# A change to a kernel

A Trainium2 kernel in raw Bass. Each change is traced through the code before it is run; then its result is given, and at the end why.

## The inputs

From the reference program:

~~~python
kernel_name = 'mk_seq_preln_d1_jaxref_r4_368b89'
~~~

The reference program's inputs, by name, type and shape:

~~~text
L0_attn_hidden_states: float32 [16, 1024, 256]
L0_attn_in_proj_w: float32 [1024, 256]
L0_attn_conv_w: float32 [512, 4]
L0_attn_conv_b: float32 [512]
L0_attn_x_proj_w: float32 [96, 512]
L0_attn_dt_proj_w: float32 [512, 64]
L0_attn_dt_proj_b: float32 [512]
L0_attn_A_log: float32 [512, 16]
L0_attn_D: float32 [512]
L0_attn_out_proj_w: float32 [256, 512]
L0_ffn_ln1_weight: float32 [256]
L0_ffn_ln1_bias: float32 [256]
L0_ffn_ln2_weight: float32 [256]
L0_ffn_ln2_bias: float32 [256]
L0_ffn_qkv_weight: float32 [512, 256]
L0_ffn_proj_weight: float32 [256, 256]
L0_ffn_router_weight: float32 [256, 8]
L0_ffn_moe_w1: float32 [8, 256, 1024]
L0_ffn_moe_w2: float32 [8, 1024, 256]
~~~

## The kernel

This version passes the check below. Parts that the changes do not touch are left out, as marked.

~~~python
from contextlib import ExitStack
import concourse.bass as bass
from concourse import mybir
F32 = mybir.dt.float32
BF16 = mybir.dt.bfloat16
I32 = mybir.dt.int32
ALU = mybir.AluOpType
ACT = mybir.ActivationFunctionType
AXX = mybir.AxisListType.X
P = 128
S, L, H = 16, 1024, 256
TOKENS = S * L
DI, NS, R, TAPS = 512, 16, 64, 4
CH = DI // P
KH = H // P
T = 512
TB = T // P
HALVES = L // T
EPS = 1e-5
# ... lines 20 to 26 stand in the diff
    def sb(self, name, shape, dtype=F32):
        return self.ctx.enter_context(self.nc.sbuf_tensor(self.prefix + name, shape, dtype))
    def ps(self, name, shape, dtype=F32):
        return self.ctx.enter_context(self.nc.psum_tensor(self.prefix + name, shape, dtype))
    def sem(self, name):
        return self.ctx.enter_context(self.nc.semaphore(self.prefix + name))
def count(block, per_block, done):
    b, half = block
    return b * (HALVES * per_block) + (half * per_block + done)
def wait(eng, sem, value):
    if isinstance(value, int) and value <= 0:
        return
    eng.wait_ge(sem, value)
def wait_apart(eng, sem, value, passed):
    if isinstance(value, int) and value <= 0:
# ... lines 42 to 48 stand in the diff
    POSITIONS = UNITS * PC
    RING = 4
    POOL_UNITS = [u for u in range(UNITS) if u % 5 in (1, 3)]
# ... lines 52 to 61 stand in the diff
            REST, REST, ("dt", 0, 1), ("out", 0, 4), ("dt", 1, 1), ("out", 1, 4), ("dt", 2, 1), REST, ("dt", 3, 1),
            REST, REST, ("z", 0, KH), ("z", 1, KH), ("z", 2, KH), ("z", 3, KH), REST, REST, REST, REST]
# ... lines 64 to 72 left out
    for kind, i, n in SIDE:
# ... lines 74 to 96 left out
    with ExitStack() as ctx:
        al = Allocator(nc, ctx, "m_")
        sb, sem = al.sb, al.sem
# ... lines 100 to 108 left out
        ident = sb("ident", [P, P])
# ... lines 110 to 135 left out
        h = sb("h", [P, RING, PC, T])
# ... lines 137 to 150 stand in the diff
        act_passed = sem("act_passed")
        x_loaded = sem("x_loaded")
# ... lines 153 to 179 left out
        summed = sem("summed")
# ... lines 181 to 188 stand in the diff
        def after(q):
            return (q[0], q[1] + 1) if q[1] < HALVES - 1 else (q[0] + 1, 0)
# ... lines 191 to 206 left out
        def _(sp):
            def wait_then(sem_, value):
                wait_apart(sp, sem_, value, sp_passed)
            def load_x(q):
                if not first(q):
                    wait_then(ln_done, count(q, 1, 0))
                sp.dma_start(xin[:], x_blocks[q[0], q[1]]).then_inc(x_loaded, 16)
# ... lines 214 to 219 left out
            def store_rows(q):
                wait_then(prep_taken, count(q, PREPS, prep_done("dbl", 0)))
                sp.dma_start(rows_bc[q[1], 0], dbl[96:96 + NS, q[1]]).then_inc(rows_stored, 16)
                sp.dma_start(rows_bc[q[1], 1], dbl[R:R + NS, q[1]]).then_inc(rows_stored, 16)
            def load_b(q, u):
# ... lines 225 to 227 left out
                sp.dma_start(bb[:, u % RING], rows_bc[q[1], 0, u % NS].partition_broadcast(P)).then_inc(b_loaded[u % RING], 16)
            def load_c(q, k):
# ... lines 230 to 234 left out
                sp.dma_start(cb[:, k % 2], rows_bc[q[1], 1, POOL_UNITS[k] % NS].partition_broadcast(P)).then_inc(c_loaded[k % 2], 16)
            load_x((0, 0))
            for dst, src in ((w_in[:], w["in_T"].rearrange("(k p) e -> p k e", p=P)),
# ... lines 238 to 242 left out
                sp.dma_start(dst, src).then_inc(s_weights, 16)
            sp.wait_ge(s_const, 7)
            w_xT = w["x_T"].rearrange("(c p) e -> p c e", p=P)
# ... lines 246 to 252 stand in the diff
            def body(b, last):
                for half in range(HALVES):
                    q = (b, half)
                    ends = last and half == HALVES - 1
                    for u in range(UNITS):
                        if u + RING - 1 < UNITS or not ends:
                            load_b(*unit_at(q, u + RING - 1))
                        to, later = unit_at(q, u + 2)
                        if later in POOL_UNITS and not (ends and to is not q):
                            load_c(to, POOL_UNITS.index(later))
                        if first(q) and u + 1 in POOL_UNITS and u == 0:
                            load_c(q, 0)
                        if u == 0 and not last:
# ... lines 266 to 273 stand in the diff
                            store_result(before(q))
            sequences(sp, body)
            g = (S - 1, HALVES - 1)
# ... lines 277 to 287 stand in the diff
            nc.gpsimd.memset(ident[:], 0.0).then_inc(s_const, 1)
# ... lines 289 to 292 left out
            nc.gpsimd.affine_select(out=ident[:], in_=ident[:], compare_op=ALU.not_equal, fill=1.0,
                                    base=0, pattern=[[-1, P]], channel_multiplier=1).then_inc(s_const, 1)
            for part, row in enumerate((0, 32, 64)):
                pool.wait_ge(s_const, 8 + part)
                nc.gpsimd.affine_select(out=pick[:], in_=pick[:], compare_op=ALU.not_equal, fill=1.0,
                                        base=-row, pattern=[[-1, NS], [0, P]], channel_multiplier=1).then_inc(s_const, 1)
            def inverse_deviation(q):
                wait(pool, stats_done, count(q, 2, 2))
                wait(pool, ln_done, count(q, 1, 0))
                nc.gpsimd.tensor_tensor(rstd[:], moments[:, :, 1], eps[:], ALU.add).then_inc(rstd_done, 1)
                nc.gpsimd.tensor_tensor(shift[:], moments[:, :, 0], minus_one[:], ALU.mult).then_inc(rstd_done, 1)
# ... lines 304 to 306 left out
                nc.gpsimd.tensor_tensor(shift[:], shift[:], rstd[:], ALU.mult).then_inc(rstd_done, 1)
            def du_part(q, part):
                cs = slice(part * PC, (part + 1) * PC)
                wait(pool, delta_done, count(q, CH, (part + 1) * PC))
                nc.gpsimd.tensor_tensor(du[:, q[1], cs], delta[:, q[1], cs], xc[:, q[1], cs], ALU.mult).then_inc(du_done, 1)
# ... lines 312 to 335 left out
            def body(b, last):
                for half in range(HALVES):
                    q = (b, half)
                    ends = last and half == HALVES - 1
                    for u in range(UNITS):
                        if u in DU_AT and not ends:
                            du_part(after(q), DU_AT.index(u))
                        if u + 2 < UNITS or not ends:
                            make_dbu(*unit_at(q, u + 2))
                        to, earlier = unit_at(q, u - 1)
                        if earlier in POOL_UNITS and not (first(q) and u == 0):
                            weigh_state(to, earlier)
                        if u == STATS_AT // PC + 2 and not last:
                            inverse_deviation(after(after(q)))
# ... lines 350 to 456 left out
            def body(b, last):
                for half in range(HALVES):
                    scan_block((b, half), last and half == HALVES - 1, not last)
# ... lines 460 to 564 left out
            def body(b, last):
                for half in range(HALVES):
                    scan_block((b, half), last and half == HALVES - 1, not last)
# ... lines 568 to 576 left out
        def _(pe):
# ... lines 578 to 653 left out
            def sum_unit(q, u):
# ... lines 655 to 666 left out
                ins.then_inc(summed, 1)
# ... lines 668 to 684 left out
            def body(b, last):
                for half in range(HALVES):
                    scan_block((b, half), last and half == HALVES - 1)
# ... lines 688 to 691 left out
            for k, (kind, i) in enumerate(out_uses):
# ... lines 693 to 699 stand in the diff
    PAIR = HEADS // KV
    GROUPS = PLACES // GL
    SP2 = S // GROUPS
    ITEMS = BLOCKS * GROUPS
    COLS = GL * PAIR * S
    SEGS = COLS // S
    X_RING, RES_RING, SIDE_BANKS = 4, 3, 4
# ... lines 707 to 711 left out
    RESIDUAL, PROJ, STATS2, NORM2, ROUTER = 21, 22, 23, 24, 26
    STEPS = ITEMS + ROUTER
    def items(step, lag):
        k = step - lag
        return (k,) if 0 <= k < ITEMS else ()
    side_order = []
    for step in range(STEPS):
        for kind, lag in (("router", ROUTER), ("norm", FRONT), ("proj", PROJ), ("q", FRONT), ("kv", FRONT),
                          ("back", TURN_BACK), ("norm2", NORM2)):
            side_order += [(kind, k) for k in items(step, lag)]
    side_index = {use: n for n, use in enumerate(side_order)}
    with ExitStack() as ctx:
        al = Allocator(nc, ctx, "a_")
        sb, sem = al.sb, al.sem
# ... lines 726 to 729 left out
        ident = sb("ident", [P, P])
# ... lines 731 to 734 left out
        one = sb("one", [P, SP2])
# ... lines 736 to 747 left out
        xT = sb("xT", [P, 2, KH, SP2 * P])
# ... lines 749 to 768 left out
        n2_sb = sb("n2", [P, 2, SP2, H])
# ... lines 770 to 775 left out
        s_w = sem("weights")
        s_const = sem("const")
        cleared = sem("cleared")
        x_loaded = [sem("x_loaded%d" % r) for r in range(X_RING)]
# ... lines 780 to 804 left out
        n2_done = sem("n2_done")
# ... lines 806 to 813 stand in the diff
        def group(k):
# ... lines 815 to 819 left out
        def turns(k, ring, n=1):
            return 16 * n * (k // ring + 1)
        @block.sync
        def _(sp):
            def load_x(k):
                b, s = part(k)
                wait(sp, n1_done, k - X_RING + 1)
                sp.dma_start(xa[:, k % X_RING], x1_b[b][:, s]).then_inc(x_loaded[k % X_RING], 16)
            def place_keys(k):
# ... lines 829 to 831 left out
                for g in range(KV):
                    rows = slice(g * HD, (g + 1) * HD)
                    sp.dma_start(kx[rows, k % 2, g], kT[rows, b % 2, l]).then_inc(k_placed[k % 2], 16)
# ... lines 835 to 876 left out
        def _(pool):
# ... lines 878 to 914 left out
            def inverse_deviation_2(k):
                wait(pool, stats2_done, 2 * k + 2)
                wait(pool, n2_done, k - 1)
                nc.gpsimd.tensor_tensor(rs2[:, k % 2], moments2[:, k % 2, :, 1], eps[:], ALU.add).then_inc(rs2_done, 1)
                pool.wait_ge(rs2_done, MADE_BY_POOL_2 * k + 1)
                nc.gpsimd.tensor_tensor(rs2[:, k % 2], rs2[:, k % 2], minus_half[:], ALU.pow).then_inc(rs2_done, 1)
            def place_values(k):
                wait(pool, v_turned, k + 1)
                wait(pool, out_made, k - 1)
                for g in range(KV):
                    rows = slice(g * S, (g + 1) * S)
# ... lines 926 to 937 stand in the diff
            act.wait_ge(s_const, 8)
            def normalise(k):
                wait(act, rs_done, MADE_BY_POOL * (k + 1))
                wait(act, norm_made, k - 1)
                for s in range(SP2):
                    ins = nc.scalar.activation(n1[:, k % 2, s], xa[:, k % X_RING, s], ACT.Identity,
                                               scale=rr[:, k % 2, s:s + 1], bias=shift_n[:, k % 2, s:s + 1])
# ... lines 945 to 953 left out
            def take_q(k):
# ... lines 955 to 958 left out
                nc.scalar.activation(qT[:, b % 2, :, s], bank, ACT.Copy, scale=HD ** -0.5).then_inc(q_taken, 1)
# ... lines 960 to 1109 left out
        def _(pe):
# ... lines 1111 to 1193 left out
            for step in range(STEPS):
# ... lines 1195 to 1209 left out
                for k in items(step, TURN_BACK):
# ... lines 1211 to 1220 stand in the diff
        raw = sb("raw", [P, B, S, E])
        prob = sb("prob", [P, TILES, E])
        best = [sb("best0", [P, TILES, E]), sb("best1", [P, TILES, E])]
        work = sb("work", [P, TILES, E])
        rank = sb("rank", [P, TILES, E])
        chosen = sb("chosen", [P, TILES, E])
        top = sb("top", [P, TOPK, TILES])
# ... lines 1228 to 1267 stand in the diff
                nc.tensor.matmul(within[:, part].rearrange("p t e -> p (t e)"), earlier[:],
                                 chosen[:, part].rearrange("p t e -> p (t e)"), start=True, stop=True)
                ins = nc.tensor.matmul(total[:, part].rearrange("p t e -> p (t e)"), ones[:],
                                       chosen[:, part].rearrange("p t e -> p (t e)"), start=True, stop=True)
            ins.then_inc(counted, 1)
        @block.vector
        def _(dve):
            n = [0]
            def after_last(ins):
                n[0] += 1
                ins.then_inc(step, 1)
                dve.wait_ge(step, n[0])
            def per_token(x):
                return x.unsqueeze(2).to_broadcast([P, TILES, E])
# ... lines 1282 to 1292 stand in the diff
            after_last(tt(prob[:], prob[:], per_token(line[:]), ALU.mult))
            for k in range(TOPK):
                after_last(nc.vector.reduce_max(top[:, k], prob[:], axis=AXX))
# ... lines 1296 to 1299 left out
                if k == 0:
                    after_last(nc.vector.scalar_tensor_tensor(out=prob[:], in0=best[0][:], scalar=-2.0, in1=prob[:],
                                                              op0=ALU.mult, op1=ALU.add))
            after_last(tt(chosen[:], best[0][:], best[1][:], ALU.add))
            after_last(tt(line[:], top[:, 0], top[:, 1], ALU.add))
# ... lines 1305 to 1316 stand in the diff
            after_last(tt(rank[:], rank[:], per_expert(first_slot[:]), ALU.add))
            for k in range(TOPK):
                after_last(tt(prob[:], best[k][:], work[:], ALU.mult))
# ... lines 1320 to 1595 stand in the diff
    from concourse.bass_utils import run_bass_kernel_spmd as _run
# ... lines 1597 to 1600 left out
    arrays = {
# ... lines 1602 to 1609 left out
        "qkv_T": qkv.transpose(1, 0, 2, 3).reshape(4 * P, H).T,
        "proj_T": proj.transpose(1, 0, 2, 3).reshape(2 * P, H),
# ... lines 1612 to 1624 stand in the diff
~~~

## The check

Each version is built for the chip and then run in the instruction-level simulator with its race detector on. The run must end, and the outputs must be finite and agree with the reference within bounds. A version can fail by a data race, a semaphore race, a deadlock, NaN or inf, wrong values, a read of memory that it has not written, or a refusal by the build. The simulator fills memory that was never written with NaN and refuses most reads of bytes that still belong to an earlier tile. The race detector takes semaphore waits and drains, with what follows from them, as order. Queue order serves between TensorE's matmuls and transposes, except in the row-tile case below; on another engine it does not order a compute instruction's write after an earlier compute instruction's read, whatever the distance. It also counts as data races, when nothing orders them, two engines on one PSUM bank and 32-partition quadrant, reads included; two matmuls from different row tiles of one tiling mode into one bank and quadrant; and two Pool instructions in which different Q7 cores both read or both write the same 16 partitions, the cores being counted from each operand's start partition. A wait on an engine's compute instruction covers its earlier compute instructions. Most reads of SBUF or PSUM bytes last written under another tensor's name are refused, padding included.

## Change 1, to the kernel above

~~~diff
--- before.py
+++ after.py
@@ -20,7 +20,9 @@
 HEADS, KV, HD = 16, 8, 16
 EXPERTS, TOPK, FFN = 8, 2, 1024
 CAP = 5120
-SLOTS = EXPERTS * CAP
+SB = 256
+NB = (TOKENS * TOPK + EXPERTS * (SB - 1)) // SB
+COLS = NB * SB // P
 class Allocator:
     def __init__(self, nc, ctx, prefix):
         self.nc, self.ctx, self.prefix = nc, ctx, prefix
@@ -42,7 +44,7 @@
         return
     eng.wait_ge(sem, value)
     eng.sem_inc(passed, 1)
-def mamba_stage(nc, x, w, x1, rows_bc, slot_rows, slot_out):
+def mamba_stage(nc, x, w, x1, rows_bc):
     PASSES, SIDE_BANKS = 2, 3
     PC = CH // PASSES
     UNITS = PASSES * NS
@@ -52,10 +54,6 @@
     VECTOR_UNITS = [u for u in range(UNITS) if u not in POOL_UNITS]
     PU, VU = len(POOL_UNITS), len(VECTOR_UNITS)
     GATE_AT = 4
-    ZEROS = 1296
-    CLEARED_AT = (6, 16)
-    ROWS_CLEARED = len(CLEARED_AT) * S * HALVES * P * ZEROS // H
-    assert SLOTS <= ROWS_CLEARED <= slot_rows.shape[0]
     REST = (None, 0, 1)
     SIDE = [("xnT", 0, 1), ("xnT", 1, 1), REST, ("x", 0, KH), ("x", 1, KH), REST, ("conv", 0, TAPS), ("x", 2, KH),
             ("conv", 1, TAPS), ("x", 3, KH), ("conv", 2, TAPS), REST, ("conv", 3, TAPS), REST, REST, ("dbl", 0, CH),
@@ -137,14 +135,12 @@
         prod = sb("prod", [P, RING, PC, T])
         h_end = sb("h_end", [P, UNITS, PC])
         xres = sb("xres", [P, TB, H])
-        zeros = sb("zeros", [P, ZEROS])
         decay = al.ps("decay", [P, PC, T])
         c_bank = al.ps("c_bank", [P, T])
         y_bank = al.ps("y_bank", [P, PC, T])
         side_bank = al.ps("side", [P, SIDE_BANKS, T])
         s_weights = sem("weights")
         s_const = sem("const")
-        cleared, dump_cleared = sem("cleared"), sem("dump_cleared")
         s_a = sem("a")
         s_diag = sem("diag")
         dve_passed, sp_passed = sem("dve_passed"), sem("sp_passed")
@@ -181,8 +177,6 @@
         end_saved = sem("end_saved")
         x_blocks = x.rearrange("s (h j p) m -> s h p j m", h=HALVES, p=P)
         x1_blocks = x1.rearrange("s (h j p) m -> s h p j m", h=HALVES, p=P)
-        cleared_rows = slot_rows[0:ROWS_CLEARED, :].rearrange("r m -> (r m)").rearrange(
-            "(s h n p z) -> s h n p z", h=HALVES, n=len(CLEARED_AT), p=P, z=ZEROS)
         block = ctx.enter_context(nc.Block())
         def before(q):
             return (q[0], q[1] - 1) if q[1] else (q[0] - 1, HALVES - 1)
@@ -246,7 +240,6 @@
             for col, src in ((0, slice(0, R)), (R, slice(R + NS, R + 2 * NS)), (96, slice(R, R + NS))):
                 sp.dma_start(w_x[:, :, col:col + src.stop - src.start], w_xT[:, :, src]).then_inc(s_weights, 16)
             load_x((0, 1))
-            sp.dma_start(slot_out[SLOTS:SLOTS + P, :], zeros[:, 0:H]).then_inc(dump_cleared, 16)
             store_rows((0, 0))
             for u in range(RING - 1):
                 load_b((0, 0), u)
@@ -266,8 +259,6 @@
                             load_x(after(after(q)))
                         if u == 1 and not first(q):
                             load_residual(before(q))
-                        if u in CLEARED_AT:
-                            sp.dma_start(cleared_rows[q[0], half, CLEARED_AT.index(u)], zeros[:]).then_inc(cleared, 16)
                         if u == STORE_ROWS_AT and not ends:
                             store_rows(after(q))
                         if u == UNITS - 3 and not first(q):
@@ -277,11 +268,8 @@
             load_residual(g)
             store_result(g)
             sp.wait_ge(x1_stored, 16 * S * HALVES)
-            sp.wait_ge(cleared, 16 * len(CLEARED_AT) * S * HALVES)
-            sp.wait_ge(dump_cleared, 16)
         @block.gpsimd
         def _(pool):
-            nc.gpsimd.memset(zeros[:], 0.0)
             nc.gpsimd.memset(minus_half[:], -0.5).then_inc(s_const, 1)
             nc.gpsimd.memset(minus_one[:], -1.0).then_inc(s_const, 1)
             nc.gpsimd.memset(eps[:], EPS).then_inc(s_const, 1)
@@ -693,7 +681,7 @@
                 wait(pe, out_taken, count(before(q), OUTS, OUTS))
                 for piece in range(4):
                     fill(q, kind, i, piece, 4)
-def attention_stage(nc, x1, w, base, n2, logits):
+def attention_stage(nc, x1, w, out, n2, logits):
     PLACES = P
     BLOCKS = L // PLACES
     GL = 16
@@ -806,8 +794,8 @@
         norm2_made, norm2_taken = sem("norm2_made"), sem("norm2_taken")
         router_made, router_taken = sem("router_made"), sem("router_taken")
         x1_b = x1.rearrange("s (b p) m -> b p s m", p=P)
-        base_b = base.rearrange("s (b p) m -> b p s m", p=P)
-        n2_b = n2.rearrange("s (b p) m -> b p s m", p=P)
+        base_b = out[0:TOKENS].rearrange("(s b p) m -> b p s m", s=S, p=P)
+        n2_b = n2.rearrange("(s b p) m -> b p s m", s=S, p=P)
         block = ctx.enter_context(nc.Block())
         def part(k):
             return k // GROUPS, slice(k % GROUPS * SP2, (k % GROUPS + 1) * SP2)
@@ -926,12 +914,12 @@
                     nc.gpsimd.dma_start(vbd[rows, k % 2, g], vtr[rows, k % 2, g % 2]).then_inc(v_placed[k % 2], 16)
             pool.wait_ge(s_const, 8)
             for step in range(STEPS):
+                for k in items(step, STATS2):
+                    inverse_deviation_2(k)
                 for k in items(step, STATS):
                     inverse_deviation(k)
                 for k in items(step, VDIAG):
                     place_values(k)
-                for k in items(step, STATS2):
-                    inverse_deviation_2(k)
         @block.scalar
         def _(act):
             act.wait_ge(s_w, 16 * 4)
@@ -1211,10 +1199,12 @@
                     turn_back(k)
                 for k in items(step, NORM2):
                     turn_norm("norm2", k, n2_sb, n2_done, norm2_made)
-def routing_stage(nc, logits, slot_of, weight_of):
+def routing_stage(nc, logits, info, weight_row):
     TILES = TOKENS // P
     B = L // P
     E = EXPERTS
+    STEPS = CAP // SB
+    SCATTERS_OPEN = 16
     with ExitStack() as ctx:
         al = Allocator(nc, ctx, "r_")
         sb, sem = al.sb, al.sem
@@ -1228,40 +1218,81 @@
         line = sb("line", [P, TILES])
         kept = sb("kept", [P, TOPK, TILES])
         slot_f = sb("slot_f", [P, TOPK, TILES])
+        place = sb("place", [P, TOPK, TILES])
+        slot_of = sb("slot_of", [P, TOPK, TILES], I32)
+        entry = sb("entry", [P, TOPK, TILES, 2])
+        token_i = sb("token_i", [P, TILES], I32)
+        empty_i = sb("empty_i", [P, SB // P], I32)
+        empty_f = sb("empty_f", [P, SB // P])
+        empty = sb("empty", [P, COLS, 2])
         desc = sb("desc", [P, E])
-        first_slot = sb("first_slot", [P, E])
         ones = sb("ones", [P, P])
         earlier = sb("earlier", [P, P])
+        block_i = sb("block_i", [P, NB], I32)
+        step_i = sb("step_i", [P, STEPS], I32)
+        row_i = sb("row_i", [P, 1], I32)
+        block_f = sb("block_f", [P, NB])
+        step_f = sb("step_f", [P, STEPS])
+        row_f = sb("row_f", [P, 1])
+        counts = sb("counts", [P, E])
+        over = sb("over", [P, E, STEPS])
+        blocks_of = sb("blocks_of", [P, E])
+        blocks_to = sb("blocks_to", [P, E])
+        first_slot = sb("first_slot", [P, E])
+        passed_e = sb("passed_e", [P, NB, E])
+        expert_f = sb("expert_f", [P, NB])
         within = al.ps("within", [P, TILES, E])
         total = al.ps("total", [P, TILES, E])
         loaded = sem("loaded")
         const = sem("const")
+        emptied = sem("emptied")
         step = sem("step")
         exped = sem("exped")
         counted = sem("counted")
-        CONST = 3 + 2 * E
-        STEP_CHOSEN = 19
+        listed = sem("listed")
+        scattered = [sem("scattered0"), sem("scattered1")]
+        CONST = 8 + E
+        STEP_EMPTY, STEP_CHOSEN = 3, 27
         block = ctx.enter_context(nc.Block())
         @block.sync
         def _(sp):
-            sp.dma_start(raw[:], logits.rearrange("b p s e -> p b s e")).then_inc(loaded, 16)
+            sp.dma_start(raw[:], logits.rearrange("b p s e -> b p (s e)").rearrange("b p z -> p b z")).then_inc(loaded, 16)
+            sp.wait_ge(step, STEP_EMPTY)
+            sp.dma_start(info.rearrange("(p c) z -> p (c z)", p=P), empty[:].rearrange("p c z -> p (c z)")).then_inc(emptied, 16)
         @block.gpsimd
         def _(pool):
+            nc.gpsimd.memset(empty[:], 0.0).then_inc(const, 1)
+            nc.gpsimd.iota(empty_i[:], pattern=[[P, SB // P]], base=TOKENS, channel_multiplier=1).then_inc(const, 1)
+            nc.gpsimd.iota(token_i[:], pattern=[[P, TILES]], base=0, channel_multiplier=1).then_inc(const, 1)
+            nc.gpsimd.iota(block_i[:], pattern=[[1, NB]], base=0, channel_multiplier=0).then_inc(const, 1)
+            nc.gpsimd.iota(step_i[:], pattern=[[SB, STEPS]], base=0, channel_multiplier=0).then_inc(const, 1)
+            nc.gpsimd.iota(row_i[:], pattern=[[0, 1]], base=0, channel_multiplier=1).then_inc(const, 1)
+            for e in range(E):
+                nc.gpsimd.memset(desc[:, e:e + 1], float(E - e)).then_inc(const, 1)
             nc.gpsimd.memset(ones[:], 1.0).then_inc(const, 1)
             nc.gpsimd.memset(earlier[:], 1.0).then_inc(const, 1)
-            for e in range(E):
-                nc.gpsimd.memset(desc[:, e:e + 1], float(E - e)).then_inc(const, 1)
-                nc.gpsimd.memset(first_slot[:, e:e + 1], float(e * CAP)).then_inc(const, 1)
-            pool.wait_ge(const, 2)
+            pool.wait_ge(const, CONST)
             nc.gpsimd.affine_select(out=earlier[:], in_=earlier[:], compare_op=ALU.is_gt, fill=0.0,
                                     base=0, pattern=[[1, P]], channel_multiplier=-1).then_inc(const, 1)
+            pool.wait_ge(listed, 1)
+            pool.wait_ge(emptied, 16)
+            for n in range(TILES * TOPK):
+                tile, k = n // TOPK, n % TOPK
+                turn = n // SCATTERS_OPEN
+                if n % SCATTERS_OPEN == 0:
+                    wait(pool, scattered[turn % 2], 16 * SCATTERS_OPEN * (turn // 2))
+                nc.gpsimd.indirect_dma_start(
+                    info, bass.IndirectOffsetOnAxis(ap=slot_of[:, k, tile:tile + 1], axis=0),
+                    entry[:, k, tile], None, bounds_check=P * COLS - 1, oob_is_err=False).then_inc(scattered[turn % 2], 16)
+            for done in scattered:
+                pool.wait_ge(done, 16 * TILES * TOPK // 2)
         @block.scalar
         def _(act):
-            act.wait_ge(step, 3)
+            act.wait_ge(step, 11)
             nc.scalar.activation(prob[:], prob[:], ACT.Exp).then_inc(exped, 1)
         @block.tensor
         def _(pe):
-            pe.wait_ge(const, CONST)
+            pe.wait_ge(const, CONST + 1)
             pe.wait_ge(step, STEP_CHOSEN)
             for half in range(2):
                 part = slice(half * TILES // 2, (half + 1) * TILES // 2)
@@ -1282,11 +1313,22 @@
             def per_expert(x):
                 return x.unsqueeze(1).to_broadcast([P, TILES, E])
             tt = nc.vector.tensor_tensor
-            dve.wait_ge(const, CONST)
+            dve.wait_ge(const, CONST + 1)
+            after_last(nc.vector.tensor_copy(empty_f[:], empty_i[:]))
+            after_last(nc.vector.tensor_copy(empty[:, :, 0].rearrange("p (n j) -> p n j", j=SB // P),
+                                             empty_f[:].unsqueeze(1).to_broadcast([P, NB, SB // P])))
+            after_last(nc.vector.tensor_copy(row_f[:], row_i[:]))
+            assert n[0] == STEP_EMPTY
+            for k in range(TOPK):
+                after_last(nc.vector.tensor_copy(entry[:, k, :, 0], token_i[:]))
+            after_last(nc.vector.tensor_copy(block_f[:], block_i[:]))
+            after_last(nc.vector.tensor_copy(step_f[:], step_i[:]))
+            after_last(nc.vector.memset(kept[:], 0.0))
             dve.wait_ge(loaded, 16)
             after_last(nc.vector.tensor_copy(prob[:].rearrange("p (s b) e -> p b s e", b=B), raw[:]))
             after_last(nc.vector.reduce_max(line[:], prob[:], axis=AXX))
             after_last(tt(prob[:], prob[:], per_token(line[:]), ALU.subtract))
+            assert n[0] == 11
             dve.wait_ge(exped, 1)
             after_last(nc.vector.reduce_sum(line[:], prob[:], axis=AXX))
             after_last(nc.vector.reciprocal(line[:], line[:]))
@@ -1305,12 +1347,19 @@
             assert n[0] == STEP_CHOSEN, n
             after_last(nc.vector.reciprocal(line[:], line[:]))
             for k in range(TOPK):
-                after_last(tt(top[:, k], top[:, k], line[:], ALU.mult))
+                after_last(tt(entry[:, k, :, 1], top[:, k], line[:], ALU.mult))
             dve.wait_ge(counted, 1)
             for e in range(E):
                 ins = nc.vector.tensor_tensor_scan(rank[:, :, e], ones[:, 0:TILES], total[:, :, e], 0.0,
                                                    ALU.mult, ALU.add)
             after_last(ins)
+            after_last(nc.vector.tensor_scalar(counts[:], rank[:, TILES - 1], float(CAP), None, ALU.min))
+            after_last(tt(over[:], counts[:].unsqueeze(2).to_broadcast([P, E, STEPS]),
+                          step_f[:].unsqueeze(1).to_broadcast([P, E, STEPS]), ALU.is_gt))
+            after_last(nc.vector.reduce_sum(blocks_of[:], over[:], axis=AXX))
+            after_last(nc.vector.tensor_tensor_scan(blocks_to[:], ones[:, 0:E], blocks_of[:], 0.0, ALU.mult, ALU.add))
+            after_last(tt(first_slot[:], blocks_to[:], blocks_of[:], ALU.subtract))
+            after_last(nc.vector.tensor_scalar(first_slot[:], first_slot[:], float(SB), None, ALU.mult))
             after_last(tt(rank[:], rank[:], total[:], ALU.subtract))
             after_last(tt(rank[:], rank[:], within[:], ALU.add))
             after_last(nc.vector.tensor_scalar(work[:], rank[:], float(CAP), None, ALU.is_lt))
@@ -1320,276 +1369,177 @@
                 after_last(nc.vector.reduce_sum(kept[:, k], prob[:], axis=AXX))
                 after_last(tt(prob[:], best[k][:], rank[:], ALU.mult))
                 after_last(nc.vector.reduce_sum(slot_f[:, k], prob[:], axis=AXX))
-            after_last(tt(weight_of[:], top[:], kept[:], ALU.mult))
-            after_last(nc.vector.scalar_tensor_tensor(out=slot_f[:], in0=slot_f[:], scalar=float(-SLOTS), in1=kept[:],
+            after_last(nc.vector.tensor_copy(slot_of[:], slot_f[:]))
+            after_last(nc.vector.tensor_scalar(slot_of[:], slot_of[:], P - 1, None, ALU.bitwise_and))
+            after_last(nc.vector.tensor_scalar(place[:], slot_of[:], COLS - 1.0 / P, None, ALU.mult))
+            after_last(nc.vector.scalar_tensor_tensor(out=slot_f[:], in0=slot_f[:], scalar=1.0 / P, in1=place[:],
+                                                      op0=ALU.mult, op1=ALU.add))
+            after_last(nc.vector.scalar_tensor_tensor(out=slot_f[:], in0=slot_f[:], scalar=float(-P * COLS), in1=kept[:],
                                                       op0=ALU.add, op1=ALU.mult))
-            after_last(nc.vector.tensor_scalar(slot_f[:], slot_f[:], float(SLOTS), None, ALU.add))
-            after_last(nc.vector.tensor_copy(slot_of[:], slot_f[:]))
-def in_pairs(eng, body):
-    body(0)
-    with eng.Fori(1, S // 2 - 1) as pair:
-        body(pair)
-    body(S // 2 - 1)
-def dispatch_stage(nc, n2, slot_of, slot_rows):
-    B = L // P
-    with ExitStack() as ctx:
-        al = Allocator(nc, ctx, "d_")
-        rows = al.sb("rows", [P, 2, B, H])
-        index = al.sb("index", [P, 2, TOPK, B], I32)
-        loaded = [al.sem("loaded0"), al.sem("loaded1")]
-        scattered = [al.sem("scattered0"), al.sem("scattered1")]
-        indexed = al.sem("indexed")
-        passed, passed_pool = al.sem("passed"), al.sem("passed_pool")
-        PER_S = 16 * TOPK * B
-        block = ctx.enter_context(nc.Block())
-        @block.sync
-        def _(sp):
-            def body(pair):
-                for half in range(2):
-                    wait_apart(sp, scattered[half], pair * PER_S, passed)
-                    sp.dma_start(rows[:, half], n2.rearrange("s (b p) m -> s p b m", p=P)[2 * pair + half]).then_inc(loaded[half], 16)
-            in_pairs(sp, body)
-        @block.vector
-        def _(dve):
-            def body(pair):
-                for half in range(2):
-                    wait(dve, scattered[half], pair * PER_S)
-                    col = pair * (2 * B) + half * B
-                    nc.vector.tensor_copy(index[:, half], slot_of[:, :, bass.ds(col, B)]).then_inc(indexed, 1)
-            in_pairs(dve, body)
-        @block.gpsimd
-        def _(pool):
-            def body(pair):
-                for half in range(2):
-                    wait(pool, loaded[half], pair * 16 + 16)
-                    wait_apart(pool, indexed, pair * 2 + (half + 1), passed_pool)
-                    for b in range(B):
-                        for k in range(TOPK):
-                            nc.gpsimd.indirect_dma_start(
-                                slot_rows, bass.IndirectOffsetOnAxis(ap=index[:, half, k, b:b + 1], axis=0),
-                                rows[:, half, b], None, bounds_check=SLOTS - 1, oob_is_err=False).then_inc(scattered[half], 16)
-            in_pairs(pool, body)
-            for half in range(2):
-                pool.wait_ge(scattered[half], S // 2 * PER_S)
-def expert_stage(nc, w, slot_rows, slot_out):
-    SB = 512
-    BLOCKS = CAP // SB
+            after_last(nc.vector.tensor_scalar(slot_f[:], slot_f[:], float(P * COLS), None, ALU.add))
+            nc.vector.tensor_copy(slot_of[:], slot_f[:]).then_inc(listed, 1)
+            after_last(tt(passed_e[:], blocks_to[:].unsqueeze(1).to_broadcast([P, NB, E]),
+                          block_f[:].unsqueeze(2).to_broadcast([P, NB, E]), ALU.is_le))
+            after_last(nc.vector.reduce_sum(expert_f[:], passed_e[:], axis=AXX))
+            after_last(nc.vector.tensor_scalar(expert_f[:], expert_f[:], float(E - 1), float(P), ALU.min, ALU.mult))
+            after_last(nc.vector.tensor_scalar(expert_f[:], expert_f[:], row_f[:], None, ALU.add))
+            after_last(nc.vector.tensor_copy(weight_row[:], expert_f[:]))
+def expert_stage(nc, w, n2, info, weight_row, out):
     FC = FFN // P
-    Y_START, T_START = 2 + 2 * BLOCKS, 4
+    J = SB // P
+    W_RING, X_RING, Y_RING, T_RING, U_RING = 3, 3, 3, 2, 4
+    PER_U = 512 // SB
+    UG = FC // PER_U
     with ExitStack() as ctx:
         al = Allocator(nc, ctx, "e_")
         sb, sem = al.sb, al.sem
-        w1 = sb("w1", [P, 2, KH, FFN])
-        w2 = sb("w2", [P, 2, FC, H])
+        w1 = sb("w1", [P, W_RING, KH, FFN])
+        w2 = sb("w2", [P, W_RING, FC, H])
         ln2 = sb("ln2", [P, 4, KH])
         ident = sb("ident", [P, P])
-        xe = sb("xe", [P, 2, 4, H])
+        listing = sb("listing", [P, COLS, 2])
+        token = sb("token", [P, COLS], I32)
+        xe = sb("xe", [P, X_RING, J, H])
         xT = sb("xT", [P, 2, KH, SB])
         a = sb("a", [P, 2, FC, SB])
-        ye = sb("ye", [P, 2, 4, H])
-        tbank = al.ps("tbank", [P, 2, SB])
-        ubank = al.ps("ubank", [P, 2, SB])
-        ybank = al.ps("ybank", [P, 2, 4, H])
-        ln_loaded = sem("ln_loaded")
-        w_loaded = [sem("w_loaded0"), sem("w_loaded1")]
-        x_loaded = [sem("x_loaded0"), sem("x_loaded1")]
+        ye = sb("ye", [P, Y_RING, J, H])
+        tbank = al.ps("tbank", [P, T_RING, KH, SB])
+        ubank = al.ps("ubank", [P, U_RING, PER_U, SB])
+        ybank = al.ps("ybank", [P, 2, J, H])
+        ln_loaded, listed = sem("ln_loaded"), sem("listed")
+        token_made = sem("token_made")
         const = sem("const")
-        t_made, t_free = sem("t_made"), sem("t_free")
+        w_loaded = [sem("w_loaded%d" % r) for r in range(W_RING)]
+        x_loaded = [sem("x_loaded%d" % r) for r in range(X_RING)]
+        t_made, t_taken = sem("t_made"), sem("t_taken")
         u_made, u_taken = sem("u_made"), sem("u_taken")
-        y_made, y_free = sem("y_made"), sem("y_free")
-        y_stored, ye_free = sem("y_stored"), sem("ye_free")
-        sp_passed = sem("sp_passed")
-        pool_passed, pe_passed = sem("pool_passed"), sem("pe_passed")
-        x_b = slot_rows.rearrange("(n j p) m -> n p j m", j=4, p=P)
-        y_b = slot_out[0:SLOTS, :].rearrange("(n j p) m -> n p j m", j=4, p=P)
-        w1_e = w["w1"].rearrange("e (k p) f -> e p k f", p=P)
-        w2_e = w["w2"].rearrange("e (c p) m -> e p c m", p=P)
+        y_made, y_taken = sem("y_made"), sem("y_taken")
+        added = sem("added")
         block = ctx.enter_context(nc.Block())
-        def each_block(eng, body, expert=None):
-            with eng.Fori(0, EXPERTS // 2) as pair:
-                for half in range(2):
-                    if expert:
-                        expert(pair, half)
-                    with eng.Fori(0, BLOCKS // 2) as two:
-                        for sub in range(2):
-                            body(pair * BLOCKS + two + half * (BLOCKS // 2), half, sub)
+        def turns(n, ring, each):
+            return 16 * each * (n // ring + 1)
         @block.sync
         def _(sp):
+            sp.dma_start(listing[:].rearrange("p c z -> p (c z)"),
+                         info.rearrange("(p c) z -> p (c z)", p=P)).then_inc(listed, 16)
             sp.dma_start(ln2[:], w["ln_vecs"]).then_inc(ln_loaded, 16)
-            sp.dma_start(xe[:, 0], x_b[0]).then_inc(x_loaded[0], 16)
-            def weights(pair, half):
-                e = pair * 2 + half
-                wait_apart(sp, y_free, e * BLOCKS + (Y_START - BLOCKS), sp_passed)
-                sp.dma_start(w1[:, half], w1_e[e]).then_inc(w_loaded[half], 16)
-                sp.dma_start(w2[:, half], w2_e[e]).then_inc(w_loaded[half], 16)
-            def body(m, half, sub):
-                n = m * 2 + sub
-                wait_apart(sp, t_free, n * 2 + T_START, sp_passed)
-                sp.dma_start(xe[:, 1 - sub], x_b[n + 1]).then_inc(x_loaded[1 - sub], 16)
-            each_block(sp, body, weights)
         @block.gpsimd
         def _(pool):
+            def load_weights(n):
+                wait(pool, y_made, n - W_RING + 1)
+                r = n % W_RING
+                for dst, src in ((w1, w["w1"]), (w2, w["w2"])):
+                    nc.gpsimd.indirect_dma_start(
+                        dst[:, r].rearrange("p k f -> p (k f)"), None, src,
+                        bass.IndirectOffsetOnAxis(ap=weight_row[:, n:n + 1], axis=0)).then_inc(w_loaded[r], 16)
+            def gather_rows(n):
+                wait(pool, t_made, n - X_RING + 1)
+                for j in range(J):
+                    col = n * J + j
+                    nc.gpsimd.indirect_dma_start(
+                        xe[:, n % X_RING, j], None, n2, bass.IndirectOffsetOnAxis(ap=token[:, col:col + 1], axis=0),
+                        bounds_check=TOKENS - 1, oob_is_err=False).then_inc(x_loaded[n % X_RING], 16)
+            def add_rows(n):
+                wait(pool, y_taken, n + 1)
+                wait(pool, added, 16 * J * n)
+                for j in range(J):
+                    col = n * J + j
+                    nc.gpsimd.indirect_dma_start(
+                        out, bass.IndirectOffsetOnAxis(ap=token[:, col:col + 1], axis=0),
+                        ye[:, n % Y_RING, j], None, compute_op=ALU.add).then_inc(added, 16)
+            load_weights(0)
+            nc.gpsimd.memset(xe[:], 0.0).then_inc(const, 1)
             nc.gpsimd.memset(ident[:], 0.0).then_inc(const, 1)
-            pool.wait_ge(const, 1)
+            pool.wait_ge(const, 2)
             nc.gpsimd.affine_select(out=ident[:], in_=ident[:], compare_op=ALU.not_equal, fill=1.0,
                                     base=0, pattern=[[-1, P]], channel_multiplier=1).then_inc(const, 1)
-            pool.sem_inc(ye_free, 2)
-            def body(m, half, sub):
-                n = m * 2 + sub
-                wait_apart(pool, y_free, n + (Y_START + 1), pool_passed)
-                nc.gpsimd.dma_start(y_b[n], ye[:, sub]).then_inc(y_stored, 16)
-                wait(pool, y_stored, n * 16 + 16)
-                pool.sem_inc(ye_free, 1)
-            each_block(pool, body)
+            pool.wait_ge(token_made, 1)
+            gather_rows(0)
+            load_weights(1)
+            gather_rows(1)
+            for n in range(NB):
+                if n + 2 < NB:
+                    gather_rows(n + 2)
+                    load_weights(n + 2)
+                if n >= 1:
+                    add_rows(n - 1)
+            add_rows(NB - 1)
+            pool.wait_ge(added, 16 * J * NB)
         @block.scalar
         def _(act):
             act.wait_ge(ln_loaded, 16)
-            act.sem_inc(t_free, T_START)
-            act.sem_inc(u_taken, 2)
-            def take_rows(n, sub):
+            def take_rows(n):
+                wait(act, t_made, n + 1)
                 for k in range(KH):
-                    wait(act, t_made, n * 2 + (k + 1))
-                    nc.scalar.activation(xT[:, sub, k], tbank[:, k], ACT.Identity, scale=ln2[:, 2, k:k + 1],
-                                         bias=ln2[:, 3, k:k + 1]).then_inc(t_free, 1)
-            take_rows(0, 0)
-            def body(m, half, sub):
-                n = m * 2 + sub
-                for c in range(FC):
-                    wait(act, u_made, n * FC + (c + 1))
-                    nc.scalar.activation(a[:, sub, c], ubank[:, c % 2], ACT.Gelu).then_inc(u_taken, 1)
-                take_rows(n + 1, 1 - sub)
-            each_block(act, body)
+                    ins = nc.scalar.activation(xT[:, n % 2, k], tbank[:, n % T_RING, k], ACT.Identity, scale=ln2[:, 2, k:k + 1],
+                                               bias=ln2[:, 3, k:k + 1])
+                ins.then_inc(t_taken, 1)
+            take_rows(0)
+            for n in range(NB):
+                wait(act, y_made, n - 1)
+                for g in range(UG):
+                    wait(act, u_made, n * UG + g + 1)
+                    nc.scalar.activation(a[:, n % 2, g * PER_U:(g + 1) * PER_U], ubank[:, (n * UG + g) % U_RING],
+                                         ACT.Gelu).then_inc(u_taken, 1)
+                if n + 1 < NB:
+                    take_rows(n + 1)
         @block.vector
         def _(dve):
-            dve.sem_inc(y_free, Y_START)
-            def body(m, half, sub):
-                n = m * 2 + sub
+            dve.wait_ge(listed, 16)
+            nc.vector.tensor_copy(token[:], listing[:, :, 0]).then_inc(token_made, 1)
+            for n in range(NB):
                 wait(dve, y_made, n + 1)
-                wait(dve, ye_free, n + 1)
-                nc.vector.tensor_copy(ye[:, sub], ybank[:, sub]).then_inc(y_free, 1)
-            each_block(dve, body)
+                wait(dve, added, 16 * J * (n - Y_RING + 1))
+                for j in range(J):
+                    col = n * J + j
+                    ins = nc.vector.tensor_scalar(ye[:, n % Y_RING, j], ybank[:, n % 2, j], listing[:, col, 1:2], None, ALU.mult)
+                ins.then_inc(y_taken, 1)
         @block.tensor
         def _(pe):
-            pe.wait_ge(const, 2)
-            def turn_rows(n, turn, sub):
-                wait(pe, x_loaded[sub], turn * 16 + 16)
+            pe.wait_ge(const, 3)
+            def turn_rows(n):
+                wait(pe, x_loaded[n % X_RING], turns(n, X_RING, J))
+                wait(pe, t_taken, n - T_RING + 1)
                 for k in range(KH):
-                    wait(pe, t_free, n * 2 + (k + T_START - 1))
-                    for j in range(4):
-                        ins = nc.tensor.transpose(tbank[:, k, j * P:(j + 1) * P], xe[:, sub, j, k * P:(k + 1) * P], ident[:])
-                    ins.then_inc(t_made, 1)
-            turn_rows(0, 0, 0)
-            def weights(pair, half):
-                wait_apart(pe, w_loaded[half], pair * 32 + 32, pe_passed)
-            def body(m, half, sub):
-                n = m * 2 + sub
-                wait(pe, t_free, n * 2 + (T_START + 2))
-                for c in range(FC):
-                    wait(pe, u_taken, n * FC + (c + 1))
-                    for k in range(KH):
-                        ins = nc.tensor.matmul(ubank[:, c % 2], w1[:, half, k, c * P:(c + 1) * P], xT[:, sub, k],
-                                               start=(k == 0), stop=(k == KH - 1))
+                    for j in range(J):
+                        ins = nc.tensor.transpose(tbank[:, n % T_RING, k, j * P:(j + 1) * P],
+                                                  xe[:, n % X_RING, j, k * P:(k + 1) * P], ident[:])
+                ins.then_inc(t_made, 1)
+            turn_rows(0)
+            for n in range(NB):
+                r = n % W_RING
+                wait(pe, w_loaded[r], turns(n, W_RING, 2))
+                wait(pe, t_taken, n + 1)
+                for g in range(UG):
+                    wait(pe, u_taken, n * UG + g - U_RING + 1)
+                    for i in range(PER_U):
+                        c = g * PER_U + i
+                        for k in range(KH):
+                            ins = nc.tensor.matmul(ubank[:, (n * UG + g) % U_RING, i], w1[:, r, k, c * P:(c + 1) * P],
+                                                   xT[:, n % 2, k], start=(k == 0), stop=(k == KH - 1))
                     ins.then_inc(u_made, 1)
-                turn_rows(n + 1, m + sub, 1 - sub)
-                wait(pe, u_taken, n * FC + (FC + 2))
-                wait(pe, y_free, n + (Y_START - 1))
-                for j in range(4):
+                if n + 1 < NB:
+                    turn_rows(n + 1)
+                wait(pe, u_taken, (n + 1) * UG)
+                wait(pe, y_taken, n - 1)
+                for j in range(J):
                     for c in range(FC):
-                        ins = nc.tensor.matmul(ybank[:, sub, j], a[:, sub, c, j * P:(j + 1) * P], w2[:, half, c],
+                        ins = nc.tensor.matmul(ybank[:, n % 2, j], a[:, n % 2, c, j * P:(j + 1) * P], w2[:, r, c],
                                                start=(c == 0), stop=(c == FC - 1))
                 ins.then_inc(y_made, 1)
-            each_block(pe, body, weights)
-def combine_stage(nc, base, slot_out, slot_of, weight_of, out):
-    B = L // P
-    with ExitStack() as ctx:
-        al = Allocator(nc, ctx, "c_")
-        rows = al.sb("rows", [P, 2, B, H])
-        got = al.sb("got", [P, 2, TOPK, B, H])
-        index = al.sb("index", [P, 2, TOPK, B], I32)
-        weight = al.sb("weight", [P, 2, TOPK, B])
-        loaded = [al.sem("loaded0"), al.sem("loaded1")]
-        gathered = [al.sem("gathered0"), al.sem("gathered1")]
-        stored = [al.sem("stored0"), al.sem("stored1")]
-        indexed, first_added, summed = al.sem("indexed"), al.sem("first_added"), al.sem("summed")
-        sp_passed, pool_passed, act_passed = al.sem("sp_passed"), al.sem("pool_passed"), al.sem("act_passed")
-        PER_S = 16 * TOPK * B
-        base_s = base.rearrange("s (b p) m -> s p b m", p=P)
-        out_s = out.rearrange("s (b p) m -> s p b m", p=P)
-        block = ctx.enter_context(nc.Block())
-        @block.sync
-        def _(sp):
-            def body(pair):
-                for half in range(2):
-                    wait_apart(sp, stored[half], pair * 16, sp_passed)
-                    sp.dma_start(rows[:, half], base_s[2 * pair + half]).then_inc(loaded[half], 16)
-            in_pairs(sp, body)
-        @block.scalar
-        def _(act):
-            def body(pair):
-                for half in range(2):
-                    wait_apart(act, summed, pair * 2 + (half + 1), act_passed)
-                    nc.scalar.dma_start(out_s[2 * pair + half], rows[:, half]).then_inc(stored[half], 16)
-            in_pairs(act, body)
-            for half in range(2):
-                act.wait_ge(stored[half], 16 * S // 2)
-        @block.gpsimd
-        def _(pool):
-            def body(pair):
-                for half in range(2):
-                    wait(pool, summed, pair * 2 + (half - 1))
-                    wait_apart(pool, indexed, pair * 4 + 2 * (half + 1), pool_passed)
-                    for b in range(B):
-                        for k in range(TOPK):
-                            nc.gpsimd.indirect_dma_start(
-                                got[:, half, k, b], None, slot_out,
-                                bass.IndirectOffsetOnAxis(ap=index[:, half, k, b:b + 1], axis=0)).then_inc(gathered[half], 16)
-            in_pairs(pool, body)
-        @block.vector
-        def _(dve):
-            def take_index(pair, half):
-                wait(dve, gathered[half], pair * PER_S)
-                wait(dve, summed, pair * 2 + (half - 1))
-                col = pair * (2 * B) + half * B
-                nc.vector.tensor_copy(index[:, half], slot_of[:, :, bass.ds(col, B)]).then_inc(indexed, 1)
-                nc.vector.tensor_copy(weight[:, half], weight_of[:, :, bass.ds(col, B)]).then_inc(indexed, 1)
-            def body(pair, ahead):
-                for half in range(2):
-                    wait(dve, loaded[half], pair * 16 + 16)
-                    wait(dve, gathered[half], pair * PER_S + PER_S)
-                    wait(dve, indexed, pair * 4 + 2 * (half + 1))
-                    for k in range(TOPK):
-                        if k:
-                            wait(dve, first_added, pair * 2 + (half + 1))
-                        for b in range(B):
-                            ins = nc.vector.scalar_tensor_tensor(
-                                out=rows[:, half, b], in0=got[:, half, k, b], scalar=weight[:, half, k, b:b + 1],
-                                in1=rows[:, half, b], op0=ALU.mult, op1=ALU.add)
-                        ins.then_inc(summed if k else first_added, 1)
-                    if ahead:
-                        take_index(pair + 1, half)
-            for half in range(2):
-                take_index(0, half)
-            with dve.Fori(0, S // 2 - 1) as pair:
-                body(pair, True)
-            body(S // 2 - 1, False)
 def build(nc, t, out):
     def scratch(name, shape):
         return nc.dram_tensor(name, shape, F32, kind="Internal").ap()
     x1 = scratch("x1", (S, L, H))
-    base = scratch("base", (S, L, H))
-    n2 = scratch("n2", (S, L, H))
+    n2 = scratch("n2", (TOKENS, H))
     logits = scratch("logits", (L // P, P, S, EXPERTS))
-    slot_rows = scratch("slot_rows", (SLOTS + 512, H))
-    slot_out = scratch("slot_out", (SLOTS + P, H))
+    info = scratch("info", (P * COLS, 2))
     rows_bc = scratch("rows_bc", (HALVES, 2, NS, T))
-    mamba_stage(nc, t["x"], t, x1, rows_bc, slot_rows, slot_out)
-    attention_stage(nc, x1, t, base, n2, logits)
-    with nc.sbuf_tensor("slot_of", [P, TOPK, TOKENS // P], I32) as slot_of, \
-            nc.sbuf_tensor("weight_of", [P, TOPK, TOKENS // P], F32) as weight_of:
-        routing_stage(nc, logits, slot_of, weight_of)
-        dispatch_stage(nc, n2, slot_of, slot_rows)
-        expert_stage(nc, t, slot_rows, slot_out)
-        combine_stage(nc, base, slot_out, slot_of, weight_of, out)
+    mamba_stage(nc, t["x"], t, x1, rows_bc)
+    attention_stage(nc, x1, t, out, n2, logits)
+    with nc.sbuf_tensor("weight_row", [P, NB], I32) as weight_row:
+        routing_stage(nc, logits, info, weight_row)
+        expert_stage(nc, t, n2, info, weight_row, out)
 def kernel(**inputs):
     import numpy as _np
     import concourse.bacc as _bacc
@@ -1612,13 +1562,13 @@
         "router": g[f + "router_weight"],
         "ln_vecs": _np.stack([g[f + n] for n in ("ln1_weight", "ln1_bias", "ln2_weight", "ln2_bias")]
                              ).reshape(4, KH, P).transpose(2, 0, 1),
-        "w1": g[f + "moe_w1"],
-        "w2": g[f + "moe_w2"],
+        "w1": g[f + "moe_w1"].reshape(EXPERTS, KH, P, FFN).transpose(0, 2, 1, 3).reshape(EXPERTS * P, KH * FFN),
+        "w2": g[f + "moe_w2"].reshape(EXPERTS, FFN // P, P, H).transpose(0, 2, 1, 3).reshape(EXPERTS * P, FFN // P * H),
     }
     arrays = {k: _np.ascontiguousarray(a) for k, a in arrays.items()}
     nc = _bacc.Bacc("TRN2", target_bir_lowering=False, num_devices=1)
     t = {k: nc.dram_tensor("in_" + k, a.shape, F32, kind="ExternalInput").ap() for k, a in arrays.items()}
-    out = nc.dram_tensor("out", (S, L, H), F32, kind="ExternalOutput").ap()
+    out = nc.dram_tensor("out", (TOKENS + SB, H), F32, kind="ExternalOutput").ap()
     build(nc, t, out)
     r = _run(nc, [{"in_" + k: a for k, a in arrays.items()}], core_ids=[0])
-    return r.results[0]["out"]
+    return r.results[0]["out"][:TOKENS].reshape(S, L, H)
~~~

### Trace

1. The hunks, in order.
- Constants: `SLOTS` goes; `SB = 256`, `NB = (32768 + 2040) // 256 = 135`, `COLS = 270`.
- `mamba_stage`: `zeros`, `cleared`, `dump_cleared`, their DMAs and final waits go.
- `attention_stage`: `base_b` now views `out[0:TOKENS]`, `n2` is flat; Pool runs `inverse_deviation_2` first in each step.
- `routing_stage`: new tiles, `info`, `weight_row`, semaphores `emptied`, `listed`, `scattered`, `CONST = 16`, step numbers 3, 11, 27.
- `dispatch_stage` and `combine_stage` go; `expert_stage` is rewritten with rings, gathers and scatter-adds into `out`.
- `build`, `kernel`: new scratch, `w1`/`w2` reshaped, `out` gets `TOKENS + SB` rows.

2. Mamba removals. The `zeros` memset carried no increment, so `s_const` counts are unchanged. The removed waits served only the removed DMAs. The global `COLS` is shadowed by attention's own `COLS = GL * PAIR * S`.

3. Pool reorder in attention. `inverse_deviation_2(k)` at step k+23 waits for `stats2_done >= 2k+2` and `n2_done >= k-1`. It now precedes the same step's `inverse_deviation` and `place_values`. A cycle would need the VectorE statistics of step k+23 to sit behind a wait on those two. The VectorE loop is left out; this stays open.

4. Routing constants. Pool increments `const`: one memset, five iotas, eight `desc` memsets, `ones`, `earlier`: 16 = `8 + E`. `affine_select` waits for 16 and makes 17, which PE and VectorE wait for. The steps: 3 copies, 2 `entry` copies, `block_f`, `step_f`, `kept` give 8; three more give 11. The old 19 plus 8 is 27. All asserts hold.

5. `info` prefill. `empty[:, :, 0]` is written at step 2; SP waits `step >= 3`. Column 1 comes from Pool's memset, ordered through `const >= 17` and then `step`. Empty entries name rows 16384 + 128·j + p, at most 16639, inside the 16640 rows of `out`. Scatters wait for `emptied >= 16`.

6. Slot arithmetic. Slot = 128c + q. `place = q·(270 − 1/128)`, and `slot/128 + place = c + 270q`, the row that `listing[q, c]` reads. 269.9921875·127 is exact in fp32. Dropped entries get 34560, above `bounds_check = 34559`, and are skipped. The blocks used number at most 135, so c ≤ 269. `weight_row = min(e, 7)·128 + p` matches the reshaped weights. On legality: `tensor_scalar(place[:], slot_of[:], ...)` reads int32, which VectorE converts; whether the builder accepts the `bitwise_and` with `P - 1` the Trainium skill does not say.

7. `slot_of` rewrite. The final copy into `slot_of` follows the `place` instruction's read through the `step` waits. It increments `listed`, and Pool waits on it; that wait covers the earlier `entry` writes. Nothing later on VectorE writes `slot_of` or `entry`.

8. Scatter semaphores. Turn 2 waits `scattered[0] >= 256`, when exactly 16 DMAs were issued on it. The final value is 8 turns × 256 = 2048 = `16*128*2//2`. Rows of `info` are unique across scatters. Each wait equals the full issued count.

9. Expert space. `w1` 24 KiB, `w2` 24, `a` 16, `xe` 6, `ye` 6, `xT` 4: far below the limit. PSUM: `tbank` 2 banks, `ubank` 4, `ybank` 2, exactly 8, one slot per bank.

10. Rings. `load_weights(n)` waits `y_made >= n-2`, the end of block n−3's use of slot n%3. PE waits `w_loaded[r] >= 32·(n//3+1)`; the next load on r needs `y_made >= n+1`, which PE makes after that wait. `gather_rows(n)` waits `t_made >= n-2`, and `x_loaded` counts 32 per turn likewise. `xT[:, (n+1)%2]` is rewritten after `t_made >= n+2`, which covers PE's matmuls of block n−1. `a[:, n%2]` waits `y_made >= n-1`. `ubank` waits `u_taken >= idx-3`, and `ybank` waits `y_taken >= n-1`. Each accumulation group finishes before the next `start=True` in its bank. Gathers skipped for empty rows leave the zeros of `memset(xe)`, ordered by `const >= 2` before the first gather, or older finite rows; their weight is 0.

11. Progress. Pool trip n needs `t_made >= n`, `y_made >= n`, then `y_taken >= n`. PE's block n−1 needs gather n, issued in trip n−2. VectorE's block n needs `added >= 32(n-2)`, from `add_rows(n-3)`, issued in trip n−2. No cycle forms.

12. `added`: can different increments meet one wait? Pool waits `added >= 32n` when exactly 2n DMAs were issued, so that wait is exact. VectorE's block n waits `added >= 32(n-2)`. For n = 3 this is 32, the pair of `add_rows(0)`. `add_rows(1)` is issued after `y_taken >= 2` and `added >= 32`, so it can be in flight when VectorE arrives. The Trainium skill, DMA: Bandwidth & Descriptors, warns that a later DMA's increments can fill a shared count. Here Pool issues the later pair only after its own wait for 32, so the value 32 is always first made by `add_rows(0)` alone. The same holds for n = 70 (2176) and n = 134 (4224). The thresholds fall on pair boundaries, and the suspicion closes on `wait(pool, added, 16 * J * n)`.

13. The two scatter-adds within one `add_rows`. No wait lies between j = 0 and j = 1. The same skill page says an accumulating DMA beside another access of the same bytes loses writes. A block belongs to one expert, so its real tokens are distinct, and the filler rows differ by j (16384+p against 16512+p). Across blocks the Pool wait of step 12 orders them. The bytes are disjoint.

14. What do the scatter-adds read? `compute_op=ALU.add` reads its destination first. Rows 0..16383 hold attention's result through `base_b`. Rows 16384..16639 are new. `base_b` covers only `out[0:TOKENS]`, and no printed line writes the tail; the old `dump_cleared` DMA that zeroed the former dump rows was removed and not replaced. Filler entries are certain: 135·256 = 34560 slots hold at most 32768 entries. `add_rows` has no `bounds_check`, and the rows are in bounds, so the add executes. The first partly filled block, at the end of expert 0, reads never-written rows of `out` and leaves NaN + 0 = NaN there. `kernel` slices those rows away before the comparison. Attention's `cleared` semaphore exists in the passing code; it predates these rows.

15. Weighing. The unwritten read of step 14 happens on every schedule and every input. The open points, the reorder of step 3 and the builder's view of step 6, are only possible, though they would come earlier. If the accumulate's read goes unflagged, the NaN stays in discarded rows and the version may pass or be reported as NaN. The forecast is a failure at the first scatter-add into `out` rows 16384 onward, as a read of memory never written.

Verdict before the run: it reads memory that it has not written, or goes out of bounds (chance of passing: 38 in 100).

### Result

The version passed the check. It also gave the right result on a Trainium2 chip.

## Why change 1 passed

A near version failed with a data race:

~~~text
RaceCondition: Single-core race (core 0)
READ(out) without proper synchronization with prior op WRITE(out) that updates e_added to 720, but this READ only waited on e_added >= 704. Both are SDMA packets (numbered per (queue, engine) ring, over the whole run, in the order their producers registered them): prior is packet #916 on SWDGE queue 0 (qPoolDynamic) engine 14; current is packet #917 on SWDGE queue 0 (qPoolDynamic) engine 14: same ring (engine 14), but no packet from #916 up to (not including) #917 carries DMB, and a bit on the later packet itself orders nothing before it. Remedy: DMB on the earlier packet (or one between them) [cut]
[cut]
~~~

From that version to this one:

~~~diff
--- before.py
+++ after.py
@@ -1223,5 +1223,6 @@
         entry = sb("entry", [P, TOPK, TILES, 2])
         token_i = sb("token_i", [P, TILES], I32)
-        empty_i = sb("empty_i", [P, 1], I32)
+        empty_i = sb("empty_i", [P, SB // P], I32)
+        empty_f = sb("empty_f", [P, SB // P])
         empty = sb("empty", [P, COLS, 2])
         desc = sb("desc", [P, E])
@@ -1262,5 +1263,5 @@
         def _(pool):
             nc.gpsimd.memset(empty[:], 0.0).then_inc(const, 1)
-            nc.gpsimd.iota(empty_i[:], pattern=[[0, 1]], base=TOKENS, channel_multiplier=1).then_inc(const, 1)
+            nc.gpsimd.iota(empty_i[:], pattern=[[P, SB // P]], base=TOKENS, channel_multiplier=1).then_inc(const, 1)
             nc.gpsimd.iota(token_i[:], pattern=[[P, TILES]], base=0, channel_multiplier=1).then_inc(const, 1)
             nc.gpsimd.iota(block_i[:], pattern=[[1, NB]], base=0, channel_multiplier=0).then_inc(const, 1)
@@ -1314,6 +1315,7 @@
             tt = nc.vector.tensor_tensor
             dve.wait_ge(const, CONST + 1)
-            after_last(nc.vector.tensor_copy(row_f[:], empty_i[:]))
-            after_last(nc.vector.tensor_scalar(empty[:, :, 0], empty[:, :, 0], row_f[:], None, ALU.add))
+            after_last(nc.vector.tensor_copy(empty_f[:], empty_i[:]))
+            after_last(nc.vector.tensor_copy(empty[:, :, 0].rearrange("p (n j) -> p n j", j=SB // P),
+                                             empty_f[:].unsqueeze(1).to_broadcast([P, NB, SB // P])))
             after_last(nc.vector.tensor_copy(row_f[:], row_i[:]))
             assert n[0] == STEP_EMPTY
@@ -1567,5 +1569,5 @@
     nc = _bacc.Bacc("TRN2", target_bir_lowering=False, num_devices=1)
     t = {k: nc.dram_tensor("in_" + k, a.shape, F32, kind="ExternalInput").ap() for k, a in arrays.items()}
-    out = nc.dram_tensor("out", (TOKENS + P, H), F32, kind="ExternalOutput").ap()
+    out = nc.dram_tensor("out", (TOKENS + SB, H), F32, kind="ExternalOutput").ap()
     build(nc, t, out)
     r = _run(nc, [{"in_" + k: a for k, a in arrays.items()}], core_ids=[0])
~~~

The place most likely to break was `add_rows`. Its two accumulating scatters into `out` (j = 0, 1) follow one `wait(pool, added, 16 * J * n)`, with no wait between them. The Trainium skill, DMA: Bandwidth & Descriptors, states that two DMAs on the same engine and queue are not ordered, so the pair is safe only on disjoint rows.

Real tokens are distinct because a block holds one expert. Filler rows are kept apart by `iota(empty_i[:], pattern=[[P, SB // P]], base=TOKENS, channel_multiplier=1)`: 16384 + p for j = 0 and 16512 + p for j = 1, inside `TOKENS + SB` rows.

The near version used `pattern=[[0, 1]]`, so both columns named 16384 + p. Its message fits: 704 = 32·22 is the wait of `add_rows(22)`, and 720 is the first scatter's completion. The racing read is likely the second scatter, on a partition empty in both columns. The message offers a DMB bit as remedy, whereas the skill page leaves barrier bits to the descriptor generators and gives the author the completion semaphore.

The tail rows of step 14 are accumulated into in this version too. Neither the check nor the chip run failed on them, and `[:TOKENS]` discards them.

The trace in hindsight. Steps 14 and 15 went wrong. Step 15 forecast "a failure at the first scatter-add into `out` rows 16384 onward, as a read of memory never written". It assumed that the accumulate's read of its own destination is refused.

The check's text lists a read of memory that the version has not written among the failures, but it names refusals only for bytes of an earlier tile or of another tensor's name, and a NaN fill for unwritten memory. The tail belongs to `out`, no printed line reads it into a compute tile or a kept row, and `[:TOKENS]` drops it. Step 15 called the access certain and leaned to failure on that ground, though it allowed that an unflagged read may pass. Why the simulator let it through is not shown by any run.

Step 14 also placed the first partly filled block "at the end of expert 0". That depends on the data, since a count of 5120 or any multiple of 256 fills its blocks. Step 13 closed the real risk, and the other counts recount correctly.

To carry over. When several accumulating scatters follow one wait, compute the destination rows of each, filler rows included, and check that they are disjoint. For an accumulate onto unwritten dump rows of a float32 DRAM output, follow whether those rows are read again, into a compute tile or a kept row, or reach a kept value before forecasting a failure.
